# A change to a kernel

A Trainium2 kernel in raw Bass. Each change is traced through the code before it is run; then its result is given, and at the end why.

## The inputs

The reference program's inputs, by name, type and shape:

~~~text
x: float32 [16, 64, 256]
ctx_768: float32 [16, 1024, 192]
L0_xattn_Wq: float32 [256, 256]
L0_xattn_bq: float32 [256]
L0_xattn_Wk: float32 [256, 192]
L0_xattn_bk: float32 [256]
L0_xattn_Wv: float32 [256, 192]
L0_xattn_bv: float32 [256]
L0_attn_w_qkv: float32 [256, 768]
L0_attn_ln_w: float32 [256]
L0_attn_w_proj: float32 [256, 256]
L0_ffn_gate_w: float32 [8, 256]
L0_ffn_w1: float32 [8, 256, 704]
L0_ffn_w2: float32 [8, 704, 256]
L0_ffn_w3: float32 [8, 256, 704]
L0_ffn_sw1: float32 [256, 384]
L0_ffn_sw2: float32 [384, 256]
L0_ffn_sw3: float32 [256, 384]
L1_xattn_Wq: float32 [256, 256]
L1_xattn_bq: float32 [256]
L1_xattn_Wkv: float32 [512, 192]
L1_xattn_bkv: float32 [512]
L1_xattn_Wo: float32 [256, 256]
L1_xattn_bo: float32 [256]
L1_attn_attention_mask: int32 [4, 512]
L1_attn_ln_attn_g: float32 [256]
L1_attn_ln_attn_b: float32 [256]
L1_attn_Wq: float32 [256, 256]
L1_attn_bq: float32 [256]
L1_attn_Wk: float32 [256, 256]
L1_attn_bk: float32 [256]
L1_attn_Wv: float32 [256, 256]
L1_attn_bv: float32 [256]
L1_attn_ln_conv_g: float32 [256]
L1_attn_ln_conv_b: float32 [256]
L1_attn_conv_w: float32 [256, 64, 4]
L1_attn_conv_b: float32 [256]
L1_attn_ln_boom_g: float32 [256]
L1_attn_ln_boom_b: float32 [256]
L1_attn_Wb: float32 [1024, 256]
L1_attn_bb: float32 [1024]
L1_attn_Wu: float32 [256, 1024]
L1_attn_bu: float32 [256]
L1_ffn_router_W: float32 [256, 8]
L1_ffn_router_b: float32 [8]
L1_ffn_W1: float32 [8, 256, 1024]
L1_ffn_b1: float32 [8, 1024]
L1_ffn_W2: float32 [8, 1024, 256]
L1_ffn_b2: float32 [8, 256]
L2_xattn_Wq: float32 [256, 512]
L2_xattn_Wk: float32 [192, 512]
L2_xattn_Wv: float32 [192, 512]
L2_xattn_Wo: float32 [512, 256]
L2_xattn_bo: float32 [256]
L2_attn_theta_log: float32 [128]
L2_attn_nu_log: float32 [128]
L2_attn_gamma_log: float32 [128]
L2_attn_B_re: float32 [128, 256]
L2_attn_B_im: float32 [128, 256]
L2_attn_C_re: float32 [256, 128]
L2_attn_C_im: float32 [256, 128]
L2_attn_D: float32 [256]
L2_ffn_Wg: float32 [256, 8]
L2_ffn_bg: float32 [8]
L2_ffn_W1: float32 [8, 256, 1024]
L2_ffn_W2: float32 [8, 256, 1024]
L2_ffn_W3: float32 [8, 1024, 256]
L3_xattn_Wq: float32 [256, 512]
L3_xattn_Wk: float32 [192, 512]
L3_xattn_Wv: float32 [192, 512]
L3_xattn_Wo: float32 [512, 256]
L3_xattn_bo: float32 [256]
L3_attn_in_proj_w: float32 [256, 1024]
L3_attn_conv_w: float32 [512, 1, 3]
L3_attn_conv_b: float32 [512]
L3_attn_x_proj_w: float32 [512, 544]
L3_attn_dt_proj_w: float32 [512, 512]
L3_attn_dt_proj_b: float32 [512]
L3_attn_out_proj_w: float32 [512, 256]
L3_attn_A_log: float32 [512, 16]
L3_attn_D_param: float32 [512]
L3_ffn_k0: bool [512, 1024]
L3_ffn_k1: bool [1024, 1024]
L3_ffn_k2: bool [1024, 256]
L3_ffn_s0: float32 []
L3_ffn_s1: float32 []
L3_ffn_s2: float32 []
~~~

## The kernel

This version passes the check below. Parts that the changes do not touch are left out, as marked.

~~~python
import concourse.bass as bass
from concourse import mybir
from contextlib import ExitStack
F32 = mybir.dt.float32
BF16 = mybir.dt.bfloat16
U8 = mybir.dt.uint8
I32 = mybir.dt.int32
ALU = mybir.AluOpType
ACT = mybir.ActivationFunctionType
AX = mybir.AxisListType
P = 128
B, S, D = 16, 64, 256
T = B * S
NT = T // P
DC = D // P
SK, CC = 1024, 192
C1 = CC - P
KT = SK // P
HALF = 512
LANDINGS = ((0, 1), (2, 3), (4, 5), (6,), (7,))
LANDING = [n for n, tiles in enumerate(LANDINGS) for _ in tiles]
class Chip:
    SEMS = 32
    def __init__(self, nc):
        self.nc = nc
        self.sets = [[nc.alloc_semaphore(f"stage_{s}_{n}") for n in range(self.SEMS)] for s in range(2)]
        self.stages = self.names = 0
        self.folded = nc.alloc_semaphore("residual_folded")
        self.rows_cleared = nc.alloc_semaphore("rows_cleared")
        self.scattered = nc.alloc_semaphore("rows_scattered")
        self.gathered = [nc.alloc_semaphore(f"rows_gathered_{n}") for n in range(len(LANDINGS))]
        self.gathered_early = [nc.alloc_semaphore(f"early_rows_gathered_{n}") for n in range(2)]
        self.moved = self.routed = 0
        self.slots_cleared = nc.alloc_semaphore("slots_cleared")
        self.slots_scattered = nc.alloc_semaphore("slots_scattered")
        self.slots_gathered = [nc.alloc_semaphore(f"slots_gathered_{n}") for n in range(len(LANDINGS))]
        self.slots_gathered_early = [nc.alloc_semaphore(f"early_slots_gathered_{n}") for n in range(2)]
        self.far = nc.alloc_semaphore("weights_of_later_stages")
        self.far_loads = 0
# ... lines 40 to 45 stand in the diff
        self.far_loads += len(loads)
    def wait_far(self, eng):
        if self.far_loads:
            eng.wait_ge(self.far, 16 * self.far_loads)
class Stage:
    def __init__(self, chip):
        self.chip, self.nc = chip, chip.nc
        self.mine = list(chip.sets[chip.stages % 2])
        self.other = chip.sets[(chip.stages + 1) % 2]
        self.first = chip.stages == 0
        chip.stages += 1
        self.stack = ExitStack()
# ... lines 58 to 62 left out
    def sbuf(self, *shape, dtype=F32):
        self.chip.names = n = self.chip.names + 1
        return self.stack.enter_context(self.nc.sbuf_tensor(f"buf{n}", list(shape), dtype))
    def psum(self, *shape):
        self.chip.names = n = self.chip.names + 1
        return self.stack.enter_context(self.nc.psum_tensor(f"acc{n}", list(shape), F32))
    def sems(self, n):
        return [self.mine.pop() for _ in range(n)]
    def sem(self):
        return self.mine.pop()
    def block(self):
        return self.stack.enter_context(self.nc.Block(no_gpsimd_drain=True))
    def clear_other_set(self, sync):
        if not self.first:
            nums = [s.num for s in self.other]
            assert max(nums) - min(nums) == len(nums) - 1
            sync.sem_clear(range(min(nums), max(nums) + 1))
class Chain:
    def __init__(self, eng, sem, base=0):
        self.eng, self.sem, self.base, self.n = eng, sem, base, 0
    def link(self, ins):
        self.n += 1
        ins.then_inc(self.sem, 1)
        self.eng.wait_ge(self.sem, self.base + self.n)
class Statistics:
    def __init__(self, chip, st, src, twice=False):
        self.src, self.twice, self.n = src, twice, chip.norm
        self.measured, self.rooted = st.sems(2)
        self.raw = st.sbuf(P, NT, 6)
    def tile(self, dve, j):
        n = self.n
        dve.bn_stats(self.raw[:, j, :], self.src[:, j, :]).then_inc(self.measured, 1)
        dve.wait_ge(self.measured, 2 * j + 1)
        dve.bn_aggr(n.mv[:, j, :], self.raw[:, j, :]).then_inc(self.measured, 1)
# ... lines 97 to 103 left out
        c.link(dve.scalar_tensor_tensor(out=n.shift[:, :], in0=n.mv[:, :, 0], scalar=-1.0, in1=n.rstd[:, :],
                                        op0=ALU.mult, op1=ALU.mult))
# ... lines 106 to 118 left out
class Norm:
    def __init__(self, sb):
        self.mv, self.eps = sb(P, NT, 2), sb(P, 1)
        self.var, self.std, self.rstd, self.shift, self.rstd2, self.shift2 = (sb(P, NT) for _ in range(6))
def idle_products(chip, pe, acc, n):
    for _ in range(n):
# ... lines 125 to 127 left out
def normed_jobs(chip, src, keep, dst, ident, jobs, loads=(), gain=None, twice=False, sets=(), setup=None, early=None,
# ... lines 129 to 132 left out
    with Stage(chip) as st:
        turned = [[st.psum(P, HALF) for h in range(2)] for c in range(DC)]
        banks = [st.psum(P, HALF) for _ in range(nbanks)]
        (cleared, dve_normed, act_normed, features_turned, dve_copied, act_copied, prepared, filled, act_done, dve_done,
         steps, act_steps) = st.sems(12)
        done = {"act": act_done, "dve": dve_done, "steps": steps, "act_steps": act_steps}
        early, then, at = early or {}, then or {}, at or {}
        statistics = Statistics(chip, st, stats) if stats is not None else None
        work = own(st, turned, banks, dve_copied, act_copied, act_steps, statistics) if own is not None else {}
        turn, counts = [], {"act": 0, "dve": 0}
        for _, _, _, on, _ in jobs:
            counts[on] += 1
            turn.append(counts[on])
        block = st.block()
        def to(c, h):
            return dst(c, h) if callable(dst) else dst[:, c, halves(h)]
        def source(c, h):
            acc = turned[c][h][:, :]
            return acc.rearrange("p (b s) -> p b s", s=S) if callable(dst) else acc
        @block.sync
        def _(sync):
            st.clear_other_set(sync)
            chip.load_far(sync, loads)
            if also is not None:
                also(sync)
        @block.vector
        def _(dve):
            for j in BY_VECTOR:
                dve.tensor_scalar(keep[:, j, :], src[:, j, :], n.mv[:, j, 0:1], rstd[:, j:j + 1],
                                  ALU.subtract, ALU.mult).then_inc(dve_normed, 1)
            for buffer, value in sets:
                dve.memset(buffer, value).then_inc(cleared, 1)
            if "dve" in early:
                early["dve"](dve)
            for h in range(2):
                dve.wait_ge(features_turned, 4 * h + 4)
                if gain is None:
                    dve.tensor_copy(to(1, h), source(1, h)).then_inc(dve_copied, 1)
                else:
                    dve.tensor_scalar(to(1, h), source(1, h), gain[:, 0, 1:2], gain[:, 1, 1:2], ALU.mult, ALU.add
                                      ).then_inc(dve_copied, 1)
            if setup is not None:
# ... lines 175 to 177 left out
                dve.sem_inc(prepared, 1)
            for i, (half, pairs, (r, w), on, write) in enumerate(jobs):
                if i in at.get("dve", {}):
                    at["dve"][i](dve, done)
                if on == "dve":
                    dve.wait_ge(filled, i + 1)
                    write(dve, banks[i % nbanks][rows(r), 0:w]).then_inc(dve_done, 1)
# ... lines 185 to 215 left out
        def _(pe):
# ... lines 217 to 231 left out
            for i, (half, pairs, (r, w), on, write) in enumerate(jobs):
                if half + 1 > halves_in:
                    halves_in = half + 1
                    pe.wait_ge(dve_copied, halves_in)
                    pe.wait_ge(act_copied, halves_in)
                if i >= nbanks:
                    before = jobs[i - nbanks][3]
                    pe.wait_ge(done[before], turn[i - nbanks])
                for k, (lhsT, rhs) in enumerate(pairs):
                    ins = pe.matmul(banks[i % nbanks][rows(r), 0:w], lhsT, rhs, start=(k == 0),
                                    stop=(k == len(pairs) - 1))
                ins.then_inc(filled, 1)
            if "pe" in work:
# ... lines 245 to 251 stand in the diff
        loaded, prepared, filled, act_done, dve_done, steps, act_steps, pool_steps = st.sems(8)
        done = {"act": act_done, "dve": dve_done, "steps": steps, "act_steps": act_steps, "pool_steps": pool_steps}
        then = then or {}
        turn, counts = [], {"act": 0, "dve": 0}
        for _, _, on, _ in jobs:
            counts[on] += 1
            turn.append(counts[on])
        statistics = Statistics(chip, st, stats, twice=twice) if stats is not None else None
        spare = st.psum(P, HALF)
        block = st.block()
        @block.sync
        def _(sync):
            st.clear_other_set(sync)
            for dst, src in loads[0::2]:
                sync.dma_start(dst, src).then_inc(loaded, 16)
            chip.load_far(sync, ahead)
            if also is not None:
                also(sync)
            chip.wait_far(sync)
        @block.tensor
        def _(pe):
            if loads:
                pe.wait_ge(loaded, 16 * len(loads))
            if setup is not None:
                pe.wait_ge(prepared, 1)
            for n, (pairs, (r, w), on, write) in enumerate(jobs):
                if n >= nbanks:
                    before = jobs[n - nbanks][2]
                    pe.wait_ge(done[before], turn[n - nbanks])
# ... lines 281 to 285 left out
                idle_products(chip, pe, spare, 4)
        @block.scalar
        def _(act):
            for dst, src in loads[1::2]:
# ... lines 290 to 295 stand in the diff
                    write(act, banks[n % nbanks][rows(r), 0:w]).then_inc(act_done, 1)
            if "act" in then:
                then["act"](act, done)
            if statistics:
                statistics.root(act)
        @block.vector
        def _(dve):
            if loads:
                dve.wait_ge(loaded, 16 * len(loads))
            if setup is not None:
# ... lines 306 to 308 left out
                dve.sem_inc(prepared, 1)
            for n, (pairs, (r, w), on, write) in enumerate(jobs):
                if on == "dve":
                    dve.wait_ge(filled, n + 1)
                    write(dve, banks[n % nbanks][rows(r), 0:w]).then_inc(dve_done, 1)
# ... lines 314 to 322 left out
            def _(pool):
                then["pool"](pool, done)
def rows(r):
    return r if isinstance(r, slice) else slice(0, r)
def copy_out(dst):
    def write(eng, acc):
        return eng.copy(dst, acc) if is_scalar_engine(eng) else eng.tensor_copy(dst, acc)
    return write
def is_scalar_engine(eng):
    return eng.engine == mybir.EngineType.Activation
# ... lines 333 to 434 stand in the diff
        n = 1
        for k in shape:
            n *= k
        v = chip.front[:, at:at + n]
        if len(shape) == 2:
            v = v.rearrange("p (a b) -> p a b", b=shape[1])
        elif len(shape) == 3:
# ... lines 442 to 445 left out
def buffers(chip, es):
    def sb(*shape, dtype=F32):
        chip.names = n = chip.names + 1
        return es.enter_context(chip.nc.sbuf_tensor(f"buf{n}", list(shape), dtype))
    return sb
def tile(j):
    return slice(j * P, (j + 1) * P)
# ... lines 453 to 455 left out
def binary_mlp(chip, X, xn, xnT, ident, w, front, ahead):
    F = 1024
    FC = F // P
    with ExitStack() as es:
        sb = buffers(chip, es)
# ... lines 461 to 464 left out
        def relu_to(dst, n):
            def write(eng, acc):
                if is_scalar_engine(eng):
                    return eng.activation(dst, acc, ACT.Relu, scale=sc[:, n:n + 1])
                return eng.tensor_scalar(dst, acc, sc[:, n:n + 1], 0.0, ALU.mult, ALU.max)
# ... lines 470 to 481 left out
        jobs = []
# ... lines 483 to 486 left out
        normed_jobs(chip, X, xn, xnT, ident, jobs,
                    loads=[(sc[:, n:n + 1], w[f"s{n}"].partition_broadcast(P)) for n in range(3)],
                    early={"dve": first_bits}, setup=more_bits, then={"dve": bits_of_vector, "act": bits_of_scalar})
        jobs = []
# ... lines 491 to 495 left out
        jobs = []
        for j in range(NT):
            def write(eng, acc, j=j):
                return eng.scalar_tensor_tensor(out=X[:, j, :], in0=acc, scalar=sc[:, 2:3], in1=X[:, j, :],
                                                op0=ALU.mult, op1=ALU.add)
# ... lines 501 to 506 left out
def conv_pool_mlp(chip, X, xn, xnT, ident, w, front, ahead):
    K, F = 4, 1024
# ... lines 509 to 511 left out
    with ExitStack() as es:
        sb = buffers(chip, es)
        H = sb(P, NT, D)
# ... lines 515 to 519 left out
        with ExitStack() as inner:
            ib = buffers(chip, inner)
            hp = ib(P, DC, B, S + PAD)
            def first_norm(act, done):
                n = chip.norm
                for j in range(NT):
                    act.activation(xn[:, j, :], X[:, j, :], ACT.Identity, bias=n.shift[:, j:j + 1],
                                   scale=n.rstd[:, j:j + 1]).then_inc(done["act_steps"], 1)
            def convolved(st, turned, banks, dve_copied, act_copied, act_steps, statistics):
                biased, filled, summed = st.sems(3)
                def on_pe(pe):
# ... lines 531 to 543 left out
                def on_dve(dve):
# ... lines 545 to 554 left out
            normed_jobs(chip, X, H, lambda c, h: hp[:, c, h * 8:h * 8 + 8, PAD:], ident, [],
                        loads=[(W[:, n, :, :], w["W" + x]) for n, x in enumerate("qkv")] +
# ... lines 557 to 559 left out
                        then={"act": first_norm}, stats=H, own=convolved)
        def pooled(st, turned, banks, dve_copied, act_copied, act_steps, statistics):
# ... lines 562 to 565 left out
            projected, evicted, queries_pooled, keyed, keys_pooled, valued, added = st.sems(7)
            def on_pe(pe):
# ... lines 568 to 599 left out
            def on_dve(dve):
# ... lines 601 to 636 left out
        normed_jobs(chip, H, xn, aT, ident, [], gain=gains[:, 1], stats=H, own=pooled)
        g = sb(P, FC, T)
        jobs = []
        for h in range(2):
            for m in range(FC):
                def write(eng, acc, m=m, h=h):
                    return eng.activation(g[:, m, halves(h)], acc, ACT.Gelu, bias=bb[:, m:m + 1])
                jobs.append((h, [(Wb[:, c, tile(m)], aT[:, c, halves(h)]) for c in range(DC)], (P, HALF), "act", write))
        normed_jobs(chip, H, xn, aT, ident, jobs, gain=gains[:, 2])
        jobs = []
        for j in range(NT):
            def write(eng, acc, j=j):
                eng.tensor_tensor(X[:, j, :], X[:, j, :], H[:, j, :], ALU.add).then_inc(chip.folded, 1)
                eng.wait_ge(chip.folded, j + 1)
                return eng.tensor_tensor(X[:, j, :], X[:, j, :], acc, ALU.add)
            jobs.append(([(g[:, k, tile(j)], Wu[:, k, :]) for k in range(FC)] + [(ones[:, :], bu[:, :])],
                         (P, D), "dve", write))
        matmul_jobs(chip, jobs, [], stats=X, ahead=ahead)
E = 8
def peeled(eng, n, first=1, last=0):
# ... lines 657 to 664 left out
    jobs = []
    for j in range(NT):
        def write(eng, acc, j=j):
            if gate_bias is None:
                return eng.tensor_copy(logits[:, j, :], acc)
            return eng.tensor_tensor(logits[:, j, :], acc, gate_bias, ALU.add)
        jobs.append((j // 4, [(xnT[:, k, tile(j)], gate[:, k, :]) for k in range(DC)], (P, E), "dve", write))
    normed_jobs(chip, X, xn, xnT, ident, jobs, loads=loads, then={"dve": lambda dve, done: chip.wait_far(dve)})
class Choice:
    def __init__(self, sb, logits, K):
        self.logits, self.K = logits, K
        self.by_expert, self.all_by_expert, self.upto = sb(P, K, E, NT), sb(P, E, NT), sb(P, E, NT)
        self.picks = self.by_expert[:, :, :, :].rearrange("p k e j -> p k j e")
        self.both = self.all_by_expert[:, :, :].rearrange("p e j -> p j e")
        self.hit, self.rest, self.ex, self.place = (sb(P, NT, E) for _ in range(4))
        self.part, self.top, self.best = sb(P, K, NT, E), sb(P, NT), sb(P, NT)
# ... lines 681 to 725 left out
    def weigh(self, c, dve, scale, over_all):
        K = self.K
# ... lines 728 to 739 left out
TILES = 26
# ... lines 741 to 744 left out
def routed_experts(chip, X, xn, xnT, ident, logits, K, tables, width, gated, loads_of, ahead, shared=None):
# ... lines 746 to 751 left out
    with ExitStack() as es:
        sb = buffers(chip, es)
        choice = Choice(sb, logits, K)
        tiles, base, grid = sb(P, E), sb(P, E), sb(P, TILES * E)
        behind, lower, tile_rows, descending, ascending, restart = (tables[n] for n in (
            "behind", "lower", "tile_rows", "descending", "ascending", "restart"))
        ones, tile_expert, half = sb(P, P), sb(P, TILES), sb(1, 2)
        expert_int, rounds_int = sb(1, TILES, dtype=I32), sb(1, 2, dtype=I32)
        row, scale = sb(P, K, NT), sb(P, K, NT)
# ... lines 761 to 785 left out
        with Stage(chip) as st:
# ... lines 787 to 808 left out
            if shared:
                s1, s3, s2, hid_s = shared
                MS = s2.shape[1]
# ... lines 812 to 1057 left out
def shared_and_routed(chip, X, xn, xnT, ident, w, gate, ahead):
    HID, SH = 704, 384
    with ExitStack() as es:
        sb = buffers(chip, es)
        logits = sb(P, NT, E)
        MS = SH // P
# ... lines 1064 to 1082 left out
        sb = buffers(chip, es)
# ... lines 1084 to 1096 left out
def capacity_experts(chip, X, xn, xnT, ident, w, front, ahead):
# ... lines 1098 to 1100 left out
    CAP = int(T / E * 1.25)
    HC = CAP // 2
    SLOTS = E * CAP
    K = 2
    RING = 4
    with ExitStack() as es:
        sb = buffers(chip, es)
# ... lines 1108 to 1112 left out
        descending, restart = sb(P, E), sb(P, E * NT)
        row, scale = sb(P, K, NT), sb(P, K, NT)
# ... lines 1115 to 1337 left out
def one_head_xattn(chip, X, xn, xnT, ident, w, front, ahead):
# ... lines 1339 to 1341 left out
    with ExitStack() as es:
        sb = buffers(chip, es)
# ... lines 1344 to 1361 left out
        def load_pairs(*pairs):
            def load(sync):
                for p in pairs:
                    load_keys(sync, p)
                    load_context(sync, p)
            return load
        load_tokens(chip, X, ident, w, load_first, load_pairs(0))
        jobs = []
        for h in range(2):
            for m in range(DC):
# ... lines 1372 to 1378 stand in the diff
                jobs.append(([(Wk[:, k, tile(n)], qT[:, k, halves(h)]) for k in range(DC)], (P, HALF),
                             ("act", "dve")[n], copy_out(dst[:, halves(h)])))
# ... lines 1381 to 1387 stand in the diff
            mixed = st.sbuf(P, CC)
            m0, m1 = st.sbuf(P, P), st.sbuf(C1 + 1, P)
            negmax, shift, total, inverse = (st.sbuf(P, PAIRS) for _ in range(4))
            acc_s = [st.psum(P, SK) for _ in range(2)]
            acc_t = st.psum(P, KT, P)
            acc_m = st.psum(P, HALF)
            acc_o, acc_m0, acc_m1 = acc_m[:, 0:CC], acc_m[:, D:D + P], acc_m[0:C1, D + P:D + 2 * P]
            acc_y = st.psum(P, HALF)
            (ones_ready, scored, max_ready, shift_ready, exp_done, turned, turned_copied, mixed_filled, inverse_ready,
             mixed_ready, mixed_turned, mixed_copied, y_filled, added) = st.sems(14)
# ... lines 1398 to 1400 left out
            def _(sync):
                st.clear_other_set(sync)
                load_pairs(3)(sync)
                for p in range(RING, PAIRS):
                    sync.wait_ge(scored, p - RING + 1)
                    load_keys(sync, p)
                    sync.wait_ge(mixed_filled, p - RING + 1)
                    load_context(sync, p)
                chip.load_far(sync, ahead)
                chip.wait_far(sync)
            @block.tensor
            def _(pe):
                def scores(p):
# ... lines 1414 to 1417 left out
                    for h in range(2):
                        for x in range(2):
                            b, to = 2 * p + x, slice(x * S, x * S + S)
                            pe.matmul(s[to, halves(h)], q0[:, b * S:b * S + S], ct0[r][x][:, halves(h)],
                                      start=True, stop=False)
                    for h in range(2):
                        for x in range(2):
                            b, to, at = 2 * p + x, slice(x * S, x * S + S), slice(h * C1, h * C1 + C1)
# ... lines 1426 to 1439 left out
                def output(p):
# ... lines 1441 to 1443 left out
                    if p:
                        pe.wait_ge(added, p)
                    pe.matmul(acc_y[:, 0:D], m0[:, :], out0[:, :], start=True, stop=False)
                    pe.matmul(acc_y[:, 0:D], m1[:, :], out1[:, :], start=False, stop=True).then_inc(y_filled, 1)
                def mix(p):
# ... lines 1449 to 1453 left out
                    for k in range(KT):
                        for x in range(2):
                            to = slice(x * S, x * S + S)
# ... lines 1457 to 1459 left out
                for i in range(PAIRS + 3):
# ... lines 1461 to 1464 left out
                    if 1 <= i <= PAIRS:
                        turn(i - 1)
                    if i >= 3:
                        output(i - 3)
# ... lines 1469 to 1476 stand in the diff
                        act.wait_ge(turned, p - 1)
                    act.activation(probs[p % 2][:, :], acc_s[p % 2][:, :], ACT.Exp, bias=shift[:, p:p + 1],
                                   accum_out=total[:, p:p + 1]).then_inc(exp_done, 1)
                def keep_mixed(p):
# ... lines 1481 to 1492 left out
            def _(dve):
# ... lines 1494 to 1505 left out
                def scale(p):
# ... lines 1507 to 1535 left out
        statistics = Statistics(chip, st, X)
        block = st.block()
        @block.vector
        def _(dve):
            dve.memset(chip.norm.eps[:, :], 1e-5).then_inc(eps_set, 1)
            dve.memset(chip.zeros[:, :], 0.0).then_inc(zeroed, 1)
            for j in range(NT):
                if j % 2 == 0:
                    dve.wait_ge(x_in[j // 2], 16)
                statistics.tile(dve, j)
            statistics.close(dve)
        @block.scalar
        def _(act):
            act.wait_ge(eps_set, 1)
            statistics.root(act)
        @block.tensor
        def _(pe):
            pe.wait_ge(zeroed, 1)
            pe.wait_ge(ident_in, 16)
            pe.wait_ge(x_in[3], 16)
            idle_products(chip, pe, spare, 6)
# ... lines 1557 to 1588 left out
        statistics = Statistics(chip, st, X)
        block = st.block()
# ... lines 1591 to 1607 left out
        def _(pool):
            pool.tensor_tensor(X[:, :, :], X[:, :, :], bias[:, :].unsqueeze(1).broadcast_to([P, NT, D]), ALU.add
                               ).then_inc(biased, 1)
# ... lines 1611 to 1760 left out
def eight_head_xattn(chip, X, xn, xnT, ident, w, Wq, ahead):
    HEADS, DH = 8, 64
# ... lines 1763 to 1765 left out
        sb = buffers(chip, es)
# ... lines 1767 to 1774 left out
                    def write(eng, acc, m=m, h=h):
                        dst = qT[:, m, halves(h)]
                        if is_scalar_engine(eng):
                            return eng.activation(dst, acc, ACT.Copy, scale=DH ** -0.5)
                        return eng.tensor_scalar(dst, acc, DH ** -0.5, None, ALU.mult)
# ... lines 1780 to 1791 left out
                            def write(eng, acc, qd=qd, n=2 * i + e, h=h):
                                dst = qd[:, 8 * h:8 * h + 8, n, :]
                                src = acc.rearrange("p (b s) -> p b s", s=S)
                                return eng.copy(dst, src) if is_scalar_engine(eng) else eng.tensor_copy(dst, src)
# ... lines 1796 to 1802 left out
def sixteen_head_xattn(chip, X, xn, xnT, ident, w, front, ahead):
    nc = chip.nc
    HEADS, DH = 16, 16
# ... lines 1806 to 1809 left out
        sb = buffers(chip, es)
# ... lines 1811 to 1814 left out
        own, shift = sb(P, 2 * DH), sb(P, DC, 4)
# ... lines 1816 to 1818 left out
        jobs = []
        for h in range(2):
            for m in range(DC):
                def write(eng, acc, m=m, h=h):
                    src = acc.rearrange("p (b s) -> p b s", s=S)
                    for t in range(4):
                        dst = a[:, 8 * h:8 * h + 8, m, t // 2, t % 2, :]
                        if is_scalar_engine(eng):
                            ins = eng.activation(dst, src, ACT.Identity, bias=shift[:, m, t:t + 1], scale=side[:, t:t + 1])
                        else:
                            ins = eng.tensor_scalar(dst, src, bq[:, m:m + 1], side[:, t:t + 1], ALU.add, ALU.mult)
                    return ins
# ... lines 1831 to 2085 left out
def selective_scan(chip, X, xn, xnT, ident, w, front, ahead):
    nc = chip.nc
    CH, NS = 512, 16
    C = CH // P
    with ExitStack() as es:
        sb = buffers(chip, es)
# ... lines 2092 to 2094 left out
        A, Dp, dtb = sb(P, NS, C), sb(P, C), sb(P, C)
        Wo = sb(P, C, D)
        early = es.enter_context(ExitStack())
# ... lines 2098 to 2105 left out
                    def write(eng, acc, m=m, h=h):
                        if m < C:
                            return eng.tensor_copy(up[:, m, 8 * h:8 * h + 8, 1:S + 1],
                                                   acc.rearrange("p (b s) -> p b s", s=S))
                        return eng.activation(gate[:, m - C, halves(h)], acc, ACT.Silu)
# ... lines 2111 to 2147 left out
                def _(sync):
                    st.clear_other_set(sync)
                    sync.wait_ge(low_ready, C + 2)
                    sync.dma_start(rows_dram, bc[NS:2 * NS, :]).then_inc(kept, 16)
                    sync.wait_ge(kept, 16)
# ... lines 2153 to 2207 left out
                    def exponents(h):
                        for m in range(C):
                            n, em = h * C + m, e[:, m, halves(h)]
                            act.wait_ge(filled, n + 1)
                            act.activation(delta[:, m, halves(h)], acc_z[n % 3][:, :], ACT.Identity, bias=dtb[:, m:m + 1])
                            act.activation(em, acc_z[n % 3][:, :], ACT.Abs, bias=dtb[:, m:m + 1]).then_inc(magnitude, 1)
                            act.wait_ge(magnitude, n + 1)
                            act.activation(em, em, ACT.Exp, scale=-1.0).then_inc(exp_done, 1)
# ... lines 2216 to 2257 left out
            def _(sync):
                st.clear_other_set(sync)
                for m in range(ROUNDS):
                    if m >= 2:
                        sync.wait_ge(out_ready, 2 * m - 2)
                    sync.dma_start(crow[m % 2][:, :], rows_dram[m % NS:m % NS + 1, :].broadcast_to([P, T])
                                   ).then_inc(rows_in[m % 2], 16)
# ... lines 2265 to 2297 left out
                def decays(n):
                    c, s = chunk(n), n // 2 % NS
                    act.wait_ge(cleared, 2)
                    if n >= 2:
                        act.wait_ge(scanned, n - 1)
                    act.activation(decay[n % 2][:, :, 1:S], delta[:, c, :].rearrange("p (b s) -> p b s", s=S)[:, :, 1:S],
                                   ACT.Exp, scale=A[:, s, c:c + 1]).then_inc(exp_done, 1)
# ... lines 2305 to 2349 left out
        jobs = []
        for j in range(NT):
            def write(eng, acc, j=j):
                return eng.tensor_tensor(X[:, j, :], X[:, j, :], acc, ALU.add)
            jobs.append(([(u[:, k, tile(j)], Wo[:, k, :]) for k in range(C)], (P, D), "dve", write))
        matmul_jobs(chip, jobs, [], stats=X, ahead=ahead)
# ... lines 2356 to 2358 left out
def local_attention(chip, X, xn, xnT, ident, w, W, ahead):
    nc = chip.nc
    DH = 16
    GROUPS = NT
    with ExitStack() as es:
        sb = buffers(chip, es)
        a, kT, v = sb(P, B, DC, 2, 2, S), sb(P, DC, T), sb(P, B, 8, 2 * DH)
        Wp, side, lnw, mask = sb(P, 4, D), sb(P, DC, 4), sb(P, DC), sb(P, 4)
        twice, causal = sb(P, P), sb(P, 8, S)
        with ExitStack() as inner:
# ... lines 2369 to 2417 left out
            with Stage(chip) as st:
# ... lines 2419 to 2423 left out
                def _(sync):
                    st.clear_other_set(sync)
                @block.tensor
                def _(pe):
                    for u, (n, c, h) in enumerate(units):
                        for q in range(4):
                            ins = pe.transpose(banks[u][:, tile(q)], qk[n][:, 4 * h + q, tile(c)], ident[:, :])
                        ins.then_inc(turned, 1)
                @block.scalar
                def _(act):
                    for u, (n, c, h) in enumerate(units):
                        if u % 2 == 0:
# ... lines 2436 to 2439 left out
                            for t in range(4):
                                act.activation(a[:, 8 * h:8 * h + 8, c, t // 2, t % 2, :],
                                               banks[u][:, :].rearrange("p (b s) -> p b s", s=S), ACT.Copy,
                                               scale=side[:, c, t:t + 1])
# ... lines 2444 to 2455 left out
        with Stage(chip) as st:
# ... lines 2457 to 2579 left out
            def _(dve):
# ... lines 2581 to 2598 left out
                def add(g):
                    dve.wait_ge(y_filled, g + 1)
                    dve.tensor_tensor(X[:, g, :], X[:, g, :], acc_y[:, 0:D], ALU.add).then_inc(added, 1)
                    dve.wait_ge(added, g + 1)
# ... lines 2603 to 2611 left out
def program(nc, w, out, stages):
    chip = Chip(nc)
    with ExitStack() as es:
        X = es.enter_context(nc.sbuf_tensor("x_tokens", [P, NT, D], F32))
        xn = es.enter_context(nc.sbuf_tensor("xn_tokens", [P, NT, D], F32))
        xnT = es.enter_context(nc.sbuf_tensor("xn_features", [P, DC, T], F32))
        ident = es.enter_context(nc.sbuf_tensor("identity", [P, P], F32))
        zeros = chip.zeros = es.enter_context(nc.sbuf_tensor("zeros", [P, D], F32))
        chip.sent_rows = nc.dram_tensor("rows_sent", [TILES * P, D], F32, kind="Internal").ap()
        chip.done_rows = nc.dram_tensor("rows_done", [TILES * P, D], F32, kind="Internal").ap()
        slots = E * int(T / E * 1.25)
        chip.slots_sent = nc.dram_tensor("slots_sent", [slots + E * T, D], F32, kind="Internal").ap()
        chip.slots_done = nc.dram_tensor("slots_done", [slots + 1, D], F32, kind="Internal").ap()
# ... lines 2625 to 2630 stand in the diff
            return {**own, "ctx": w["ctx"], "ctxT": w["ctxT"], "x": w["x"], "identity": w["identity"]}
        fronts = [FRONTS[s](chip, sub(s + "_")) for s in stages] + [((), [])]
        chip.first_loads = fronts[0][1]
        chip.ident = ident
        for n, s in enumerate(stages):
            LAYERS[s](chip, X, xn, xnT, ident, sub(s + "_"), fronts[n][0], fronts[n + 1][1])
        with Stage(chip) as st:
            stored = nc.alloc_semaphore("x_stored")
            block = st.block()
            @block.sync
            def _(sync):
                st.clear_other_set(sync)
                sync.dma_start(out, X[:, :, :]).then_inc(stored, 16)
                sync.wait_ge(stored, 16)
# ... lines 2645 to 2648 left out
def layouts(inputs):
    import numpy as np
    a = {k: np.asarray(v) for k, v in inputs.items()}
    def kpn(m):
        return m.reshape(-1, P, m.shape[-1]).transpose(1, 0, 2)
    o = {"x": kpn(a["x"].reshape(T, D)), "identity": np.eye(P, dtype=np.float32)}
    for n in ("theta_log", "nu_log", "gamma_log"):
        o["L2_attn_" + n] = a["L2_attn_" + n].reshape(P, 1)
    for n in ("B_re", "B_im"):
# ... lines 2658 to 2664 stand in the diff
        o["L3_ffn_" + n] = a["L3_ffn_" + n].reshape(1)
    def cols(v):
        return v.reshape(-1, P).T
    p = "L1_attn_"
    by_group = a[p + "conv_w"].reshape(DC, 2, 64, 64, 4).transpose(1, 3, 0, 4, 2)
    o[p + "conv_w"] = np.zeros((2, 64, DC, 4, 2, 64), np.float32)
# ... lines 2671 to 2712 left out
    own = (np.arange(P)[:, None] // S == np.arange(2)[None]).astype(np.float32)
# ... lines 2714 to 2723 left out
    o[q + "twice"] = np.tile(np.eye(S, dtype=np.float32), (2, 2))
# ... lines 2725 to 2755 left out
    for q in ("L0_ffn_", "L1_ffn_", "L2_ffn_"):
        o[q + "behind"] = -np.tril(np.ones((P, P), np.float32))
        o[q + "descending"], o[q + "ascending"] = E - e, e + 1
        o[q + "restart"] = np.tile(np.arange(NT) > 0, E).astype(np.float32)
# ... lines 2760 to 2777 left out
~~~

## The check

Each version is built for the chip and then run in the instruction-level simulator with its race detector on. The run must end, and the outputs must be finite and agree with the reference within bounds. A version can fail by a data race, a semaphore race, a deadlock, NaN or inf, wrong values, a read of memory that it has not written, or a refusal by the build. The simulator fills memory that was never written with NaN and refuses most reads of bytes that still belong to an earlier tile.

## Change 1, to the kernel above

~~~diff
--- before.py
+++ after.py
@@ -40,6 +40,7 @@
         self.keys_in = [nc.alloc_semaphore(f"keys_in_{n}") for n in range(4)]
         self.context_in = [nc.alloc_semaphore(f"context_in_{n}") for n in range(4)]
         self.lam_ready, self.angle_ready = nc.alloc_semaphore("lambda_ready"), nc.alloc_semaphore("angle_ready")
+        self.phase_steps = nc.alloc_semaphore("phase_steps")
     def load_far(self, sync, loads):
         for to, source in loads:
             sync.dma_start(to, source).then_inc(self.far, 16)
@@ -245,7 +246,7 @@
                 work["pe"](pe)
             if statistics:
                 idle_products(chip, pe, turned[0][0], 4)
-def matmul_jobs(chip, jobs, loads, setup=None, nbanks=6, then=None, stats=None, twice=False, ahead=(), also=None):
+def matmul_jobs(chip, jobs, loads, setup=None, nbanks=6, then=None, stats=None, twice=False, ahead=(), also=None, first=None):
     nc = chip.nc
     with Stage(chip) as st:
         banks = [st.psum(P, HALF) for _ in range(nbanks)]
@@ -290,6 +291,8 @@
                 act.dma_start(dst, src).then_inc(loaded, 16)
             if loads:
                 act.wait_ge(loaded, 16 * len(loads))
+            if first is not None:
+                first(act)
             for n, (pairs, (r, w), on, write) in enumerate(jobs):
                 if on == "act":
                     act.wait_ge(filled, n + 1)
@@ -333,102 +336,142 @@
 def halves(h):
     return slice(h * HALF, (h + 1) * HALF)
 def lru_front(chip, w):
-    Bre, Bim, par = front_views(chip, (DC, P), (DC, P), (3,))
-    return (Bre, Bim, par), [(par[:, n:n + 1], w[name]) for n, name in enumerate(("theta_log", "nu_log", "gamma_log"))] + [
-        (Bre[:, :, :], w["B_re"]), (Bim[:, :, :], w["B_im"])]
+    Bre, Bim = front_views(chip, (DC, P), (DC, P))
+    return (Bre, Bim), [(Bre[:, :, :], w["B_re"]), (Bim[:, :, :], w["B_im"])]
+class Phases:
+    def __init__(self, chip, sb, w):
+        self.chip = chip
+        self.par, self.restart = sb(P, 3), sb(P, S)
+        self.tmp, self.scratch = sb(P, 8), sb(P, 2, S)
+        self.cos, self.sin = sb(P, S + 1), sb(P, S + 1)
+        self.drive_cos, self.drive_sin, self.minus_cos, self.minus_sin = (sb(P, S) for _ in range(4))
+        self.loads = [(self.par[:, n:n + 1], w["L2_attn_" + x]) for n, x in enumerate(("theta_log", "nu_log", "gamma_log"))
+                      ] + [(self.restart[:, :], w["L2_attn_restart"].partition_broadcast(P))]
+        self.theta, self.rate, self.gamma, self.size = (self.tmp[:, n:n + 1] for n in range(4))
+        self.steps = 0
+    def exponents(self, act):
+        chip, par = self.chip, self.par
+        act.activation(self.theta, par[:, 0:1], ACT.Exp)
+        act.activation(self.rate, par[:, 1:2], ACT.Exp)
+        act.activation(self.gamma, par[:, 2:3], ACT.Exp).then_inc(chip.lam_ready, 1)
+        act.wait_ge(chip.lam_ready, 1)
+        act.activation(self.size, self.rate, ACT.Exp, scale=-1.0).then_inc(chip.lam_ready, 1)
+    def angle(self, pool):
+        tmp = self.tmp
+        c = Chain(pool, self.chip.phase_steps, self.steps)
+        pool.wait_ge(self.chip.lam_ready, 2)
+        c.link(pool.tensor_scalar(tmp[:, 4:5], self.theta, 0.15915494309189535, 12582912.0, ALU.mult, ALU.add))
+        c.link(pool.tensor_scalar(tmp[:, 4:5], tmp[:, 4:5], -12582912.0, None, ALU.add))
+        for part in (6.28125, 0.0019350051879882812, 3.0199e-07):
+            c.link(pool.scalar_tensor_tensor(out=self.theta, in0=tmp[:, 4:5], scalar=-part, in1=self.theta,
+                                             op0=ALU.mult, op1=ALU.add))
+        c.link(pool.tensor_scalar(tmp[:, 5:6], self.theta, 3.1415925, -3.1415925, ALU.min, ALU.max))
+        c.link(pool.tensor_scalar(tmp[:, 6:7], tmp[:, 5:6], 0.0, None, ALU.max))
+        c.link(pool.scalar_tensor_tensor(out=tmp[:, 6:7], in0=tmp[:, 6:7], scalar=-2.0, in1=tmp[:, 5:6],
+                                         op0=ALU.mult, op1=ALU.add))
+        pool.tensor_scalar(tmp[:, 6:7], tmp[:, 6:7], 1.5707963267948966, None, ALU.add
+                           ).then_inc(self.chip.angle_ready, 1)
+        self.steps += c.n
+    def sines(self, act):
+        act.wait_ge(self.chip.angle_ready, 1)
+        act.activation(self.sin[:, 1:2], self.tmp[:, 5:6], ACT.Sin)
+        act.activation(self.cos[:, 1:2], self.tmp[:, 6:7], ACT.Sin).then_inc(self.chip.lam_ready, 1)
+    def table(self, pool):
+        cos, sin = self.cos, self.sin
+        c = Chain(pool, self.chip.phase_steps, self.steps)
+        c.link(pool.memset(cos[:, 0:1], 1.0))
+        c.link(pool.memset(sin[:, 0:1], 0.0))
+        pool.wait_ge(self.chip.lam_ready, 3)
+        for n in range(6):
+            k = 1 << n
+            a, b, u, v = cos[:, k:k + 1], sin[:, k:k + 1], cos[:, 1:k + 1], sin[:, 1:k + 1]
+            t0, t1, new = self.scratch[:, 0, 0:k], self.scratch[:, 1, 0:k], slice(k + 1, 2 * k + 1)
+            c.link(pool.tensor_scalar(t0, v, b, None, ALU.mult))
+            c.link(pool.tensor_scalar(t1, u, b, None, ALU.mult))
+            c.link(pool.scalar_tensor_tensor(out=cos[:, new], in0=u, scalar=a, in1=t0, op0=ALU.mult, op1=ALU.subtract))
+            c.link(pool.scalar_tensor_tensor(out=sin[:, new], in0=v, scalar=a, in1=t1, op0=ALU.mult, op1=ALU.add))
+        pool.tensor_scalar(self.drive_cos[:, :], cos[:, 0:S], self.gamma, None, ALU.mult)
+        pool.tensor_scalar(self.drive_sin[:, :], sin[:, 0:S], self.gamma, None, ALU.mult)
+        pool.tensor_scalar(self.minus_cos[:, :], cos[:, 0:S], -1.0, None, ALU.mult)
+        pool.tensor_scalar(self.minus_sin[:, :], sin[:, 0:S], -1.0, None, ALU.mult)
 def lru(chip, X, xn, xnT, ident, w, front, ahead):
     nc = chip.nc
-    Bre, Bim, par = front
+    Bre, Bim = front
+    ph = chip.phases
     with ExitStack() as es:
-        def sb(*shape):
-            chip.names = n = chip.names + 1
-            return es.enter_context(nc.sbuf_tensor(f"lru{n}", list(shape), F32))
-        Cre, Cim, Drow = sb(P, D), sb(P, D), sb(P, D)
-        re = [sb(P, T), sb(P, T)]
-        im = [sb(P, T), sb(P, T)]
-        g = sb(P, 1)
-        lam = sb(P, 6, 3)
-        tmp = sb(P, 8)
-        big = sb(P, T)
-        def first_exponentials(act):
-            act.activation(tmp[:, 0:1], par[:, 0:1], ACT.Exp)
-            act.activation(tmp[:, 1:2], par[:, 1:2], ACT.Exp)
-            act.activation(g[:, :], par[:, 2:3], ACT.Exp).then_inc(chip.lam_ready, 1)
-            act.wait_ge(chip.lam_ready, 1)
-            act.activation(tmp[:, 2:3], tmp[:, 1:2], ACT.Exp, scale=-1.0).then_inc(chip.lam_ready, 1)
-        def turn_angle(dve, done):
-            c = Chain(dve, done["steps"])
-            c.link(dve.engine_nop())
-            chip.wait_far(dve)
-            dve.wait_ge(chip.lam_ready, 2)
-            c.link(dve.tensor_scalar(tmp[:, 3:4], tmp[:, 0:1], 0.15915494309189535, 12582912.0,
-                                     ALU.mult, ALU.add))
-            c.link(dve.tensor_scalar(tmp[:, 3:4], tmp[:, 3:4], -12582912.0, None, ALU.add))
-            for part in (6.28125, 0.0019350051879882812, 3.0199e-07):
-                c.link(dve.scalar_tensor_tensor(out=tmp[:, 0:1], in0=tmp[:, 3:4], scalar=-part,
-                                                in1=tmp[:, 0:1], op0=ALU.mult, op1=ALU.add))
-            c.link(dve.tensor_scalar(tmp[:, 4:5], tmp[:, 0:1], 3.1415925, -3.1415925, ALU.min, ALU.max))
-            c.link(dve.tensor_scalar(tmp[:, 5:6], tmp[:, 4:5], -1.0, None, ALU.mult))
-            c.link(dve.tensor_tensor(tmp[:, 5:6], tmp[:, 5:6], tmp[:, 4:5], ALU.min))
-            dve.tensor_scalar(tmp[:, 5:6], tmp[:, 5:6], 1.5707963267948966, None,
-                              ALU.add).then_inc(chip.angle_ready, 1)
-            dve.wait_ge(chip.lam_ready, 3)
-            c.link(dve.tensor_tensor(lam[:, 0, 0:1], tmp[:, 7:8], tmp[:, 2:3], ALU.mult))
-            c.link(dve.tensor_tensor(lam[:, 0, 1:2], tmp[:, 6:7], tmp[:, 2:3], ALU.mult))
-            for k in range(6):
-                a, b = lam[:, k, 0:1], lam[:, k, 1:2]
-                c.link(dve.tensor_scalar(lam[:, k, 2:3], b, -1.0, None, ALU.mult))
-                if k < 5:
-                    a2, b2 = lam[:, k + 1, 0:1], lam[:, k + 1, 1:2]
-                    c.link(dve.tensor_tensor(tmp[:, 6:7], b, b, ALU.mult))
-                    c.link(dve.scalar_tensor_tensor(out=a2, in0=a, scalar=a, in1=tmp[:, 6:7],
-                                                    op0=ALU.mult, op1=ALU.subtract))
-                    c.link(dve.tensor_tensor(b2, a, b, ALU.mult))
-                    c.link(dve.tensor_scalar(b2, b2, 2.0, None, ALU.mult))
-        def sines(act, done):
-            act.wait_ge(chip.angle_ready, 1)
-            act.activation(tmp[:, 6:7], tmp[:, 4:5], ACT.Sin)
-            act.activation(tmp[:, 7:8], tmp[:, 5:6], ACT.Sin).then_inc(chip.lam_ready, 1)
-        jobs = []
-        for h in range(2):
-            for dst, wt in ((re[0], Bre), (im[0], Bim)):
-                def write(eng, acc, dst=dst, h=h):
-                    return eng.activation(dst[:, halves(h)], acc, ACT.Copy, scale=g[:, 0:1])
-                jobs.append((h, [(wt[:, k, :], xnT[:, k, halves(h)]) for k in range(DC)], (P, HALF), "act", write))
-        normed_jobs(chip, X, xn, xnT, ident, jobs,
-                    loads=[(Cre[:, :], w["C_re"]), (Cim[:, :], w["C_im"]), (Drow[:, :], w["D"].partition_broadcast(P))],
-                    early={"act": first_exponentials}, then={"dve": turn_angle, "act": sines})
-        with Stage(chip) as st:
-            dsteps = st.sem()
-            block = st.block()
-            @block.sync
-            def _(sync):
-                st.clear_other_set(sync)
-            @block.vector
-            def _(dve):
-                c = Chain(dve, dsteps)
-                for k in range(6):
-                    s = 1 << k
-                    v = [[t[i][:, :].rearrange("p (b s) -> p b s", s=S) for i in (k % 2, 1 - k % 2)] for t in (re, im)]
-                    a, b, nb = (lam[:, k, n:n + 1] for n in range(3))
-                    (r0, r1), (i0, i1) = v
-                    for (src, dst, other, coef) in ((r0, r1, i0, nb), (i0, i1, r0, b)):
-                        dve.tensor_copy(dst[:, :, 0:s], src[:, :, 0:s])
-                        c.link(dve.scalar_tensor_tensor(out=dst[:, :, s:S], in0=src[:, :, 0:S - s], scalar=a,
-                                                        in1=src[:, :, s:S], op0=ALU.mult, op1=ALU.add))
-                        c.link(dve.scalar_tensor_tensor(out=dst[:, :, s:S], in0=other[:, :, 0:S - s], scalar=coef,
-                                                        in1=dst[:, :, s:S], op0=ALU.mult, op1=ALU.add))
-                c.link(dve.tensor_scalar(im[1][:, :], im[0][:, :], -1.0, None, ALU.mult))
+        sb = buffers(chip, es)
+        Cre, Cim, Dd = sb(P, D), sb(P, D), sb(P, DC, P)
+        decay = sb(P, T)
+        state = [sb(P, T) for _ in range(2)]
+        back = [sb(P, T) for _ in range(4)]
+        part, drive = [sb(P, HALF) for _ in range(4)], [sb(P, HALF) for _ in range(2)]
+        def by_batch(t):
+            return t.rearrange("p (b s) -> p b s", s=S)
+        def decays(act, done):
+            act.activation(by_batch(decay[:, :]), ph.restart[:, :].unsqueeze(1).broadcast_to([P, B, S]), ACT.Copy,
+                           scale=ph.size).then_inc(done["act_steps"], 1)
+        def recurrence(st, turned, banks, dve_copied, act_copied, act_steps, statistics):
+            driven, steps, turned_back, read_out, added = st.sems(5)
+            out = [turned[n % 2][n // 2] for n in range(4)]
+            def on_pe(pe):
+                for h in range(2):
+                    pe.wait_ge(dve_copied, h + 1)
+                    pe.wait_ge(act_copied, h + 1)
+                    for n, wt in enumerate((Bre, Bim)):
+                        for k in range(DC):
+                            ins = pe.matmul(banks[2 * h + n][:, :], wt[:, k, :], xnT[:, k, halves(h)], start=(k == 0),
+                                            stop=(k == DC - 1))
+                        ins.then_inc(driven, 1)
+                pe.wait_ge(act_copied, 2)
+                chip.wait_far(pe)
                 for j in range(NT):
-                    c.link(dve.tensor_tensor(big[:, 0:D], xn[:, j, :], Drow[:, :], ALU.mult))
-                    c.link(dve.tensor_tensor(X[:, j, :], X[:, j, :], big[:, 0:D], ALU.add))
-        jobs = []
-        for j in range(NT):
-            def write(eng, acc, j=j):
-                return eng.tensor_tensor(X[:, j, :], X[:, j, :], acc, ALU.add)
-            t = slice(j * P, (j + 1) * P)
-            jobs.append(([(re[0][:, t], Cre[:, :]), (im[1][:, t], Cim[:, :])], (P, D), "dve", write))
-        matmul_jobs(chip, jobs, [], stats=X, ahead=ahead)
+                    if j % 4 == 0:
+                        pe.wait_ge(turned_back, j // 4 + 1)
+                    if j >= 4:
+                        pe.wait_ge(added, j - 3)
+                    for n, C in enumerate((Cre, Cre, Cim, Cim)):
+                        pe.matmul(out[j % 4][:, 0:D], back[n][:, tile(j)], C[:, :], start=(n == 0), stop=False)
+                    for k in range(DC):
+                        ins = pe.matmul(out[j % 4][:, tile(k)], xnT[:, k, tile(j)], Dd[:, k, :], start=False,
+                                        stop=(k == DC - 1))
+                    ins.then_inc(read_out, 1)
+                pe.wait_ge(added, 5)
+            def on_dve(dve):
+                c = Chain(dve, steps)
+                half = [P, B // 2, S]
+                def table(t):
+                    return t[:, 0:S].unsqueeze(1).broadcast_to(half)
+                def times(to, value, t):
+                    return dve.tensor_tensor(by_batch(to), by_batch(value), table(t), ALU.mult)
+                for h in range(2):
+                    re, im = banks[2 * h][:, :], banks[2 * h + 1][:, :]
+                    dve.wait_ge(driven, 2 * h + 1)
+                    c.link(times(part[0][:, :], re, ph.drive_cos))
+                    c.link(times(part[3][:, :], re, ph.drive_sin))
+                    dve.wait_ge(driven, 2 * h + 2)
+                    c.link(times(part[1][:, :], im, ph.drive_sin))
+                    c.link(times(part[2][:, :], im, ph.drive_cos))
+                    c.link(dve.tensor_tensor(drive[0][:, :], part[0][:, :], part[1][:, :], ALU.add))
+                    c.link(dve.tensor_tensor(drive[1][:, :], part[2][:, :], part[3][:, :], ALU.subtract))
+                    dve.wait_ge(act_steps, 1)
+                    for n in range(2):
+                        c.link(dve.tensor_tensor_scan(state[n][:, halves(h)], decay[:, halves(h)], drive[n][:, :], 0.0,
+                                                      ALU.mult, ALU.add))
+                    g, f = state[0][:, halves(h)], state[1][:, halves(h)]
+                    c.link(times(back[0][:, halves(h)], g, ph.cos))
+                    c.link(times(back[1][:, halves(h)], f, ph.minus_sin))
+                    c.link(times(back[2][:, halves(h)], f, ph.minus_cos))
+                    c.link(times(back[3][:, halves(h)], g, ph.minus_sin))
+                    dve.sem_inc(turned_back, 1)
+                for j in range(NT):
+                    dve.wait_ge(read_out, j + 1)
+                    dve.tensor_tensor(X[:, j, :], X[:, j, :], out[j % 4][:, 0:D], ALU.add).then_inc(added, 1)
+                    dve.wait_ge(added, j + 1)
+                    statistics.tile(dve, j)
+            return {"pe": on_pe, "dve": on_dve}
+        normed_jobs(chip, X, xn, xnT, ident, [],
+                    loads=[(Cre[:, :], w["C_re"]), (Cim[:, :], w["C_im"]), (Dd[:, :, :], w["D"])],
+                    also=lambda sync: chip.load_far(sync, ahead), then={"act": decays}, stats=X, own=recurrence)
 def front_views(chip, *shapes):
     views, at = [], 0
     for shape in shapes:
@@ -1372,7 +1415,8 @@
                 def write(eng, acc, m=m, h=h):
                     return eng.tensor_scalar(qT[:, m, halves(h)], acc, bq[:, m:m + 1], D ** -0.5, ALU.add, ALU.mult)
                 jobs.append((h, [(Wq[:, k, tile(m)], xnT[:, k, halves(h)]) for k in range(DC)], (P, HALF), "dve", write))
-        normed_jobs(chip, X, xn, xnT, ident, jobs, also=load_pairs(1))
+        normed_jobs(chip, X, xn, xnT, ident, jobs, also=load_pairs(1), loads=chip.phases.loads,
+                    then={"dve": lambda dve, done: chip.wait_far(dve)})
         jobs = []
         for h in range(2):
             for n, dst in enumerate((q0, q1)):
@@ -1381,7 +1425,8 @@
         for p in range(PAIRS):
             jobs.append(([(qT[:, k, tile(p)], bk[:, k:k + 1]) for k in range(DC)], (P, 1), ("act", "dve")[p % 2],
                          copy_out(of_bias[:, p:p + 1])))
-        matmul_jobs(chip, jobs, [], also=load_pairs(2))
+        matmul_jobs(chip, jobs, [], first=chip.phases.exponents,
+                    then={"pool": lambda pool, done: chip.phases.angle(pool)}, also=load_pairs(2))
         with Stage(chip) as st:
             probs = [st.sbuf(P, SK) for _ in range(2)]
             probsT = [st.sbuf(P, KT, P) for _ in range(2)]
@@ -1469,8 +1514,12 @@
                     if 2 <= i <= PAIRS + 1:
                         mix(i - 2)
                 idle_products(chip, pe, acc_s[0], 4)
+            @block.gpsimd
+            def _(pool):
+                chip.phases.table(pool)
             @block.scalar
             def _(act):
+                chip.phases.sines(act)
                 def exponent(p):
                     act.wait_ge(shift_ready, p + 1)
                     if p >= 2:
@@ -2625,6 +2674,7 @@
         chip.slots_early = nc.dram_tensor("slots_early", [slots - slots // E + 1, D], F32, kind="Internal").ap()
         chip.sent, chip.done = (r.rearrange("(n p) d -> n p d", p=P) for r in (chip.sent_rows, chip.done_rows))
         chip.norm = Norm(buffers(chip, es))
+        chip.phases = Phases(chip, buffers(chip, es), w)
         chip.front = es.enter_context(nc.sbuf_tensor("first_weights", [P, FRONT], F32))
         def sub(prefix):
             own = {k[len(prefix):]: v for k, v in w.items() if k.startswith(prefix)}
@@ -2658,7 +2708,10 @@
         o["L2_attn_" + n] = kpn(a["L2_attn_" + n].T)
     for n in ("C_re", "C_im"):
         o["L2_attn_" + n] = a["L2_attn_" + n].T
-    o["L2_attn_D"] = a["L2_attn_D"]
+    o["L2_attn_D"] = np.zeros((P, DC, P), np.float32)
+    for c in range(DC):
+        np.fill_diagonal(o["L2_attn_D"][:, c], a["L2_attn_D"][c * P:(c + 1) * P])
+    o["L2_attn_restart"] = (np.arange(S) > 0).astype(np.float32)
     for n in ("k0", "k1", "k2"):
         o["L3_ffn_" + n] = np.ascontiguousarray(kpn(a["L3_ffn_" + n])).view(np.int32)
     for n in ("s0", "s1", "s2"):
~~~

### Trace

1. The hunks, in order.
 - `Chip`: new semaphore `phase_steps`, outside the two stage sets.
 - `matmul_jobs`: new parameter `first`, run on the scalar engine after its loads and before its jobs.
 - `lru_front`: drops `par`; Bre and Bim remain as views of `chip.front`.
 - `Phases`: persistent tables (`par`, `restart`, `tmp`, `scratch`, `cos`, `sin`, four scaled tables), computed on ACT and Pool.
 - `lru`: one `normed_jobs` stage with `own=recurrence`; uses the four `turned` banks and `banks[0..3]`; loads `ahead` through `also`.
 - `one_head_xattn`: loads the phase inputs, runs `exponents` and `angle` in the `matmul_jobs` stage, `sines` and `table` in the last stage, which follows it.
 - `program`: creates `chip.phases`. `layouts`: D becomes [P, DC, P] diagonals, and `L2_attn_restart` is new.

2. Inputs of `Phases`. `loads=chip.phases.loads` goes through `chip.load_far(sync, loads)`, 4 DMAs of 16 each. The new `then` on DVE calls `chip.wait_far(dve)`. The sync body is built before the vector body, so `far_loads` includes the four. DVE cannot leave the stage before they land, and `exponents` runs in the next one. `w["L2_attn_restart"]` is written by `layouts` under that name.

3. `lam_ready` and `angle_ready`. ACT writes theta and rate, then gamma with an increment to 1, waits for 1, and writes size with an increment to 2. Pool waits for 2. `angle` has 2 + 3 + 3 = 8 links, so `self.steps` is 8; its ninth instruction raises `angle_ready`. `sines` waits for `angle_ready` 1 and raises `lam_ready` to 3, for which `table` waits. `table`'s chain starts at base 8, so its first wait is 9. These semaphores are not in a cleared set. No cycle appears: ACT in the last stage waits only for an increment made in the stage before.

4. Table values. `tmp[:, 6]` is max(x, 0) times -2 plus x, that is -|x|, then plus pi/2: its sine is cos x. With n = 0, k = 1 and index 2 comes from index 1; n = 2 has k = 4 and fills 5..8; n = 5 has k = 32 and fills 33..64, inside S + 1 = 65 columns. The signs are those of cos(k+m) and sin(k+m). Each link waits before the next Pool read.

5. The last four Pool writes (`drive_cos` to `minus_sin`) carry no increment, and the block is `Block(no_gpsimd_drain=True)`. Does anything order them before DVE's reads in `lru`? The printed code does not show what the block's end does for Pool, nor which stages intervene. This remains an open doubt, not a proved fault.

6. Recurrence algebra. `drive[0]` = re cos + im sin and `drive[1]` = im cos - re sin, scaled by gamma. The scan multiplies by `decay`, which is 0 at s = 0 and `size` elsewhere. The four `back` products are g cos and -f sin against Cre, -f cos and -g sin against Cim, which is Re(x)Cre - Im(x)Cim. D enters through `xnT` times a diagonal into columns `tile(k)`. `np.fill_diagonal` acts on a view, so it fills `o`. Values agree if the operands are intact.

7. PSUM and waits. `out[0..3]` are turned[0][0], turned[1][0], turned[0][1], turned[1][1]. PE has waited for both copies of both halves before reusing them. At j = 0 it waits for `turned_back` 1; at j = 4 for 2 and `added` 1; at j = 7 for `added` 4. DVE raises `turned_back` to 2 before its add loop, so there is no cycle. `pe.wait_ge(added, 5)` covers j = 4, the last user of turned[0][0], before the idle products write it. `start=True` at n = 0 clears the bank's bits and covers columns 0:256, so the D products add, as the Trainium skill's PSUM page states for later matmuls.

8. The moved load of `ahead`. The old code gave it to the closing `matmul_jobs(chip, jobs, [], stats=X, ahead=ahead)`, two stages after the matmuls that read Bre and Bim. The new call has `also=lambda sync: chip.load_far(sync, ahead)` inside the very stage where PE executes `pe.matmul(banks[2 * h + n][:, :], wt[:, k, :], xnT[:, k, halves(h)], ...)` with `wt` in (Bre, Bim). Do the destinations share bytes with Bre and Bim?

9. `front_views` starts with `views, at = [], 0` and cuts `v = chip.front[:, at:at + n]`. There is one `chip.front`, named `first_weights`, with no second half printed. Bre is columns 0..255 and Bim 256..511. `program` builds all fronts by `FRONTS[s](chip, ...)` and passes `fronts[n + 1][1]` as `ahead`. A next layer whose front uses `front_views` therefore starts at column 0, on top of Bre. The layouts name an `L2_ffn_` with routing tables, so a layer after `L2_attn` is plausible. Its front function is in unprinted lines, as is the list of stages; an empty list would remove the hazard.

10. Could sync be held until the matmuls end? Its body is `st.clear_other_set(sync)`, `chip.load_far(sync, loads)`, `also(sync)`. `load_far` is only `sync.dma_start(to, source).then_inc(self.far, 16)` per load. No wait on `driven` or on anything else precedes it. PE reads Bre only after the normalisation, the transposes and both copies of half 0, and the second time after half 1. The DMA write starts at the head of the stage. PE's later `chip.wait_far(pe)` orders the DMA only before the readout loop, after all eight Bre/Bim matmuls. So write and read are unordered, and a DMA landing early would also put the next layer's weights into the drive.

11. The other carriers of `ahead` agree with that reading: `one_head_xattn` loads it in its last stage, after the stage with Wq, and `selective_scan` in its closing `matmul_jobs`.

12. Space. `lru` now holds 256 + 256 + 256 + 1024 + 2048 + 4096 + 2048 + 1024 = 11008 floats, about 43 KiB; the total cannot be formed. `Phases` adds about 2.3 KiB throughout.

13. Weighing. The unguarded overwrite of `chip.front` while PE still has to read Bre and Bim is unordered on every schedule, given a next front with loads. The bare Pool writes of step 5 are a lesser doubt, of the same class. Wrong values would follow from the early DMA, but the race detector should report the conflicting accesses first. The forecast is a data race on `chip.front`.

Verdict before the run: it fails with a data race (chance of passing: 9 in 100).

### Result

The version was refused by the build.

~~~text
ValueError: I-333: Engine Pool is invalid for TensorScalarPtr instruction. Must be DVE. A scalar_tensor_tensor runs only on the Vector engine (DVE), and the compiler refuses the program. Use nc.vector.scalar_tensor_tensor
  line 325, in matmul_jobs: @block.gpsimd
  line 327, in _: then["pool"](pool, done)
  line 1429, in <lambda>: then={"pool": lambda pool, done: chip.phases.angle(pool)}, also=load_pairs(2))
  line 366, in angle: c.link(pool.scalar_tensor_tensor(out=self.theta, in0=tmp[:, 4:5], scalar=-part, in1=self.theta,
~~~

## Trying a fix

The build refuses Pool for `TensorScalarPtr`: the message traces `scalar_tensor_tensor` in `angle`, called through `then["pool"]`. Moving the angle arithmetic from the vector engine to Pool set it off. The same call closes `angle` and appears twice in each round of `table`. A repair needs Pool forms: an immediate `tensor_scalar` followed by `tensor_tensor`. Per-partition scalars become broadcast operands, so no pointer scalar is left on Pool; whether those calls would meet the same rule is not shown. Keeping Pool preserves the change's purpose. Two doubts of the trace are closed too: the last four table writes of step 5 carry no increment, and the `ahead` load of steps 8 to 10 likely overwrites Bre and Bim before the eight drive matmuls read them.

~~~diff
--- before.py
+++ after.py
@@ -364,10 +364,9 @@
         c.link(pool.tensor_scalar(tmp[:, 4:5], tmp[:, 4:5], -12582912.0, None, ALU.add))
         for part in (6.28125, 0.0019350051879882812, 3.0199e-07):
-            c.link(pool.scalar_tensor_tensor(out=self.theta, in0=tmp[:, 4:5], scalar=-part, in1=self.theta,
-                                             op0=ALU.mult, op1=ALU.add))
+            c.link(pool.tensor_scalar(tmp[:, 7:8], tmp[:, 4:5], -part, None, ALU.mult))
+            c.link(pool.tensor_tensor(self.theta, self.theta, tmp[:, 7:8], ALU.add))
         c.link(pool.tensor_scalar(tmp[:, 5:6], self.theta, 3.1415925, -3.1415925, ALU.min, ALU.max))
-        c.link(pool.tensor_scalar(tmp[:, 6:7], tmp[:, 5:6], 0.0, None, ALU.max))
-        c.link(pool.scalar_tensor_tensor(out=tmp[:, 6:7], in0=tmp[:, 6:7], scalar=-2.0, in1=tmp[:, 5:6],
-                                         op0=ALU.mult, op1=ALU.add))
+        c.link(pool.tensor_scalar(tmp[:, 6:7], tmp[:, 5:6], 0.0, -2.0, ALU.max, ALU.mult))
+        c.link(pool.tensor_tensor(tmp[:, 6:7], tmp[:, 6:7], tmp[:, 5:6], ALU.add))
         pool.tensor_scalar(tmp[:, 6:7], tmp[:, 6:7], 1.5707963267948966, None, ALU.add
                            ).then_inc(self.chip.angle_ready, 1)
@@ -387,12 +386,16 @@
             a, b, u, v = cos[:, k:k + 1], sin[:, k:k + 1], cos[:, 1:k + 1], sin[:, 1:k + 1]
             t0, t1, new = self.scratch[:, 0, 0:k], self.scratch[:, 1, 0:k], slice(k + 1, 2 * k + 1)
-            c.link(pool.tensor_scalar(t0, v, b, None, ALU.mult))
-            c.link(pool.tensor_scalar(t1, u, b, None, ALU.mult))
-            c.link(pool.scalar_tensor_tensor(out=cos[:, new], in0=u, scalar=a, in1=t0, op0=ALU.mult, op1=ALU.subtract))
-            c.link(pool.scalar_tensor_tensor(out=sin[:, new], in0=v, scalar=a, in1=t1, op0=ALU.mult, op1=ALU.add))
-        pool.tensor_scalar(self.drive_cos[:, :], cos[:, 0:S], self.gamma, None, ALU.mult)
-        pool.tensor_scalar(self.drive_sin[:, :], sin[:, 0:S], self.gamma, None, ALU.mult)
-        pool.tensor_scalar(self.minus_cos[:, :], cos[:, 0:S], -1.0, None, ALU.mult)
-        pool.tensor_scalar(self.minus_sin[:, :], sin[:, 0:S], -1.0, None, ALU.mult)
+            a, b = a.broadcast_to([P, k]), b.broadcast_to([P, k])
+            c.link(pool.tensor_tensor(t0, v, b, ALU.mult))
+            c.link(pool.tensor_tensor(t1, u, b, ALU.mult))
+            c.link(pool.tensor_tensor(cos[:, new], u, a, ALU.mult))
+            c.link(pool.tensor_tensor(cos[:, new], cos[:, new], t0, ALU.subtract))
+            c.link(pool.tensor_tensor(sin[:, new], v, a, ALU.mult))
+            c.link(pool.tensor_tensor(sin[:, new], sin[:, new], t1, ALU.add))
+        gamma = self.gamma.broadcast_to([P, S])
+        c.link(pool.tensor_tensor(self.drive_cos[:, :], cos[:, 0:S], gamma, ALU.mult))
+        c.link(pool.tensor_tensor(self.drive_sin[:, :], sin[:, 0:S], gamma, ALU.mult))
+        c.link(pool.tensor_scalar(self.minus_cos[:, :], cos[:, 0:S], -1.0, None, ALU.mult))
+        c.link(pool.tensor_scalar(self.minus_sin[:, :], sin[:, 0:S], -1.0, None, ALU.mult))
 def lru(chip, X, xn, xnT, ident, w, front, ahead):
     nc = chip.nc
@@ -411,6 +414,11 @@
             act.activation(by_batch(decay[:, :]), ph.restart[:, :].unsqueeze(1).broadcast_to([P, B, S]), ACT.Copy,
                            scale=ph.size).then_inc(done["act_steps"], 1)
+        front_read = []
+        def load_ahead(sync):
+            sync.wait_ge(front_read[0], 4)
+            chip.load_far(sync, ahead)
         def recurrence(st, turned, banks, dve_copied, act_copied, act_steps, statistics):
             driven, steps, turned_back, read_out, added = st.sems(5)
+            front_read.append(driven)
             out = [turned[n % 2][n // 2] for n in range(4)]
             def on_pe(pe):
@@ -472,5 +480,5 @@
         normed_jobs(chip, X, xn, xnT, ident, [],
                     loads=[(Cre[:, :], w["C_re"]), (Cim[:, :], w["C_im"]), (Dd[:, :, :], w["D"])],
-                    also=lambda sync: chip.load_far(sync, ahead), then={"act": decays}, stats=X, own=recurrence)
+                    also=load_ahead, then={"act": decays}, stats=X, own=recurrence)
 def front_views(chip, *shapes):
     views, at = [], 0
~~~

In `Phases`, Pool now issues only memsets, immediate `tensor_scalar` and `tensor_tensor`. Column 7 of `tmp` is free, and the chain counts its longer link list itself. The wait for `driven` 4 precedes the `ahead` load, while PE waits for that load only after its drive matmuls, so no cycle appears. Risks are a left-out line that waits for `far` earlier, a refused broadcast of a one-column view, and SBUF space, whose total cannot be formed. Chance of passing: 72 in 100.

The patched version passed the check.

The run confirms that the check accepts the patched version, which was not run on a chip. The replacements cure the refusal. The wait on `driven` and the four added links are more order than the refusal needed; the wait gives up overlap of the `ahead` load with the drive matmuls. The overwrite of Bre and Bim, and a refusal of pointer scalars, were guesses; the first rests on left-out lines. The call does not close `angle`: `pool.tensor_scalar(tmp[:, 6:7], tmp[:, 6:7], 1.5707963267948966` follows it.

## Why change 1 failed

The rule that decides is the builder's: `scalar_tensor_tensor` is an instruction of the Vector engine alone, and the compiler refuses a program that gives it to Pool. The deleted `turn_angle` issued the same kind of arithmetic as `dve.scalar_tensor_tensor`; the engine was what kept it legal there.

On a chip. The build refuses this version, so no program exists and nothing reaches a chip.

The trace in hindsight. Step 13 and the verdict went wrong: they forecast a data race, where the build refused the program. Steps 3 and 4 missed the fault. They counted Pool's links and checked table signs, and never asked whether each Pool instruction is legal on Pool. The line `c.link(pool.scalar_tensor_tensor(` stood in the diff, beside removed lines reading `dve.scalar_tensor_tensor`; that change of engine was the place to ask. The restriction had to be known as a builder rule.

The counts hold: 2 + 3 + 3 = 8 links, and `table`'s first wait is 9.

The second fault named, in steps 8 to 10, was not run, because a build refusal comes before any race. The patched version holds the load back until `driven` is 4, and it links the four Pool writes of step 5. Its pass therefore neither confirms nor excludes either hazard.

To carry over. When a change moves arithmetic from the Vector engine to Pool, check each instruction kind for legality on Pool before tracing order; here the builder takes `scalar_tensor_tensor` only on the Vector engine.
